# Expert weights loaded earlier through a new arena order, plus a reordered output-projection pipeline (SP, DVE and PE)

A Trainium2 kernel in raw Bass, reviewed for correctness before it was run.

## The reference

~~~python
import numpy as np
import jax
import jax.numpy as jnp
def _softmax(x, axis=-1):
    return jax.nn.softmax(x, axis=axis)
def _gelu(x):
    return jax.nn.gelu(x, approximate=True)
def _silu(x):
    return jax.nn.silu(x)
def _sigmoid(x):
    return jax.nn.sigmoid(x)
def _layernorm(x, axis=-1, eps=1e-05):
    m = jnp.mean(x, axis=axis, keepdims=True)
    v = jnp.var(x, axis=axis, keepdims=True)
    return (x - m) / jnp.sqrt(v + eps)
def _scatter_add(tgt, idx, src, axis=0):
    return tgt.at[idx].add(src)
def _segment_sum(src, seg, n):
    return jax.ops.segment_sum(src, seg, n)
kernel_name = 'mk_perceiver_d1_seqx_r8_1e314c'
def setup_inputs(seed: int=0):
    np.random.seed(seed)
    _w = jnp.asarray
    def _rec_inputs():
        import jax
        import jax.numpy as jnp
        _rk = jax.random.key(seed)
        x = 7.22e-05 + 1 * jax.random.normal(jax.random.fold_in(_rk, 1), (1, 128, 512), jnp.float32)
        _lenS = 128 - jax.random.randint(jax.random.fold_in(_rk, 7), (1,), 0, max(1, 128 // 4) + 1, jnp.int32)
        _lenS2 = 2048 - jax.random.randint(jax.random.fold_in(_rk, 8), (1,), 0, max(1, 2048 // 4) + 1, jnp.int32)
        _ctx_4096P = jax.random.normal(jax.random.fold_in(_rk, 11), (1, 16, 512), jnp.float32)
        _ctx_4096c = jax.random.dirichlet(jax.random.fold_in(_rk, 511), 0.3 * jnp.ones((16,), jnp.float32), (1, 2048))
        _ctx_4096t = jnp.einsum('bsk,bkd->bsd', _ctx_4096c, _ctx_4096P)
        _ctx_4096t = _ctx_4096t * jax.lax.rsqrt(jnp.mean(jnp.square(_ctx_4096t)) + 1e-12) * 0.953939
        ctx_4096 = 4.13588e-05 + 0.999923 * (_ctx_4096t + 0.3 * jax.random.normal(jax.random.fold_in(_rk, 611), (1, 2048, 512), jnp.float32))
        return (x, ctx_4096)
    x, ctx_4096 = _rec_inputs()
    def _L0_xattn_setup():
        import jax, jax.numpy as jnp
        import numpy as np
        DIM = 512
        NUM_HEADS = 32
        NUM_KV_HEADS = 8
        HEAD_DIM = DIM // NUM_HEADS
        KV_DIM = DIM // (NUM_HEADS // NUM_KV_HEADS)
        B, S = (1, 256)
        key = jax.random.key(seed)
        ks = jax.random.split(key, 7)
        w_scale = DIM ** (-0.5)
        return {'query': jax.random.normal(ks[0], (B, S, DIM), jnp.float32), 'key': jax.random.normal(ks[1], (B, S, DIM), jnp.float32), 'value': jax.random.normal(ks[2], (B, S, DIM), jnp.float32), 'Wq': jax.random.normal(ks[3], (DIM, DIM), jnp.float32) * w_scale, 'Wk': jax.random.normal(ks[4], (DIM, KV_DIM), jnp.float32) * w_scale, 'Wv': jax.random.normal(ks[5], (DIM, KV_DIM), jnp.float32) * w_scale, 'Wo': jax.random.normal(ks[6], (DIM, DIM), jnp.float32) * w_scale}
    _L0_xattn_all = _L0_xattn_setup()
    _L0_xattn_in = {k: v for k, v in _L0_xattn_all.items() if k in ('Wq', 'Wk', 'Wv', 'Wo')}
    del _L0_xattn_all
    def _L0_attn_setup():
        import jax, jax.numpy as jnp
        import numpy as np
        H_SIZE = 512
        NH = 128
        HD = 64
        SS = 128
        K = 4
        NG = 8
        CHUNK = 128
        INTER = NH * HD
        CONV_DIM = INTER + 2 * NG * SS
        PROJ = INTER + CONV_DIM + NH
        DT_MIN, DT_MAX = (0.001, 100.0)
        EPS = 1e-05
        GROUP = INTER // NG
        def _ssd(x, Bm, Cm, D, dt, dt_bias):
            Bsz, S, H, P = x.shape
            N = Bm.shape[-1]
            A = -jnp.arange(1, H + 1, dtype=jnp.float32)
            dt = jnp.clip(jax.nn.softplus(dt + dt_bias), DT_MIN, DT_MAX)
            rep = H // Bm.shape[2]
            Bh = jnp.repeat(Bm, rep, axis=2)
            Ch = jnp.repeat(Cm, rep, axis=2)
            nc, L = (S // CHUNK, CHUNK)
            xc = x.reshape(Bsz, nc, L, H, P)
            dtc = dt.reshape(Bsz, nc, L, H)
            Bc = Bh.reshape(Bsz, nc, L, H, N)
            Cc = Ch.reshape(Bsz, nc, L, H, N)
            dA = jnp.swapaxes(dtc, 2, 3) * A[None, None, :, None]
            cs = jnp.cumsum(dA, axis=-1)
            seg = cs[..., :, None] - cs[..., None, :]
            tri = jnp.tril(jnp.ones((L, L), dtype=bool))
            Lmat = jnp.where(tri, jnp.exp(seg), 0.0)
            xdt = xc * dtc[..., None]
            scores = jnp.einsum('bclhn,bcshn->bchls', Cc, Bc) * Lmat
            Ydiag = jnp.einsum('bchls,bcshp->bclhp', scores, xdt)
            decay_states = jnp.exp(cs[..., -1:] - cs)
            states = jnp.einsum('bclhn,bchl,bclhp->bchpn', Bc, decay_states, xdt)
            chunk_decay = jnp.exp(cs[..., -1])
            def step(carry, inp):
                st, cd = inp
                new = carry * cd[:, :, None, None] + st
                return (new, carry)
            st_seq = jnp.moveaxis(states, 1, 0)
            cd_seq = jnp.moveaxis(chunk_decay, 1, 0)
            init = jnp.zeros_like(st_seq[0])
            _, prev = jax.lax.scan(step, init, (st_seq, cd_seq))
            prev = jnp.moveaxis(prev, 0, 1)
            Yoff = jnp.einsum('bclhn,bchpn,bchl->bclhp', Cc, prev, jnp.exp(cs))
            Y = (Ydiag + Yoff).reshape(Bsz, S, H, P) + x * D[None, None, :, None]
            return Y
        key = jax.random.key(seed)
        ks = jax.random.split(key, 5)
        s = 0.02
        return {'hidden_states': jax.random.normal(ks[0], (1, 256, H_SIZE), jnp.float32), 'in_proj_w': jax.random.normal(ks[1], (PROJ, H_SIZE), jnp.float32) * s, 'conv_w': jax.random.normal(ks[2], (CONV_DIM, 1, K), jnp.float32) * 0.1, 'conv_b': jnp.zeros((CONV_DIM,), jnp.float32), 'dt_bias': jnp.ones((NH,), jnp.float32), 'D': jnp.ones((NH,), jnp.float32), 'norm_w': jnp.ones((INTER,), jnp.float32), 'out_proj_w': jax.random.normal(ks[3], (H_SIZE, INTER), jnp.float32) * s}
    _L0_attn_all = _L0_attn_setup()
    _L0_attn_in = {k: v for k, v in _L0_attn_all.items() if k in ('in_proj_w', 'conv_w', 'conv_b', 'dt_bias', 'D', 'norm_w', 'out_proj_w')}
    del _L0_attn_all
    def _L0_ffn_setup():
        import jax, jax.numpy as jnp
        import numpy as np
        TOP_K = 2
        key = jax.random.key(seed)
        k0, k1, k2 = jax.random.split(key, 3)
        B, S, D, H, E = (4, 256, 512, 512, 8)
        sc = 1.0 / np.sqrt(D).astype(np.float32)
        x = jax.random.normal(k0, (B, S, D), dtype=jnp.float32)
        W_gate = jax.random.normal(k1, (D, E), dtype=jnp.float32) * sc
        b_gate = jnp.zeros((E,), dtype=jnp.float32)
        W_e = jax.random.normal(k2, (E, D, H), dtype=jnp.float32) * sc
        b_e = jnp.zeros((E, H), dtype=jnp.float32)
        return {'x': x, 'W_gate': W_gate, 'b_gate': b_gate, 'W_e': W_e, 'b_e': b_e}
    _L0_ffn_all = _L0_ffn_setup()
    _L0_ffn_in = {k: v for k, v in _L0_ffn_all.items() if k in ('W_gate', 'b_gate', 'W_e', 'b_e')}
    del _L0_ffn_all
    return {'x': x, 'ctx_4096': ctx_4096, 'L0_xattn_Wq': _L0_xattn_in['Wq'], 'L0_xattn_Wk': _L0_xattn_in['Wk'], 'L0_xattn_Wv': _L0_xattn_in['Wv'], 'L0_xattn_Wo': _L0_xattn_in['Wo'], 'L0_attn_in_proj_w': _L0_attn_in['in_proj_w'], 'L0_attn_conv_w': _L0_attn_in['conv_w'], 'L0_attn_conv_b': _L0_attn_in['conv_b'], 'L0_attn_dt_bias': _L0_attn_in['dt_bias'], 'L0_attn_D': _L0_attn_in['D'], 'L0_attn_norm_w': _L0_attn_in['norm_w'], 'L0_attn_out_proj_w': _L0_attn_in['out_proj_w'], 'L0_ffn_W_gate': _L0_ffn_in['W_gate'], 'L0_ffn_b_gate': _L0_ffn_in['b_gate'], 'L0_ffn_W_e': _L0_ffn_in['W_e'], 'L0_ffn_b_e': _L0_ffn_in['b_e']}
def reference(x, ctx_4096, L0_xattn_Wq, L0_xattn_Wk, L0_xattn_Wv, L0_xattn_Wo, L0_attn_in_proj_w, L0_attn_conv_w, L0_attn_conv_b, L0_attn_dt_bias, L0_attn_D, L0_attn_norm_w, L0_attn_out_proj_w, L0_ffn_W_gate, L0_ffn_b_gate, L0_ffn_W_e, L0_ffn_b_e):
    import jax
    import jax.numpy as jnp
    def _L0_xattn_ref(query, key, value, Wq, Wk, Wv, Wo):
        import jax, jax.numpy as jnp
        import numpy as np
        DIM = 512
        NUM_HEADS = 32
        NUM_KV_HEADS = 8
        HEAD_DIM = DIM // NUM_HEADS
        KV_DIM = DIM // (NUM_HEADS // NUM_KV_HEADS)
        B, S = (1, 256)
        b, sq, _ = query.shape
        _, sk, _ = key.shape
        rep = NUM_HEADS // NUM_KV_HEADS
        q = (query @ Wq).reshape(b, sq, NUM_HEADS, HEAD_DIM).transpose(0, 2, 1, 3)
        k = (key @ Wk).reshape(b, sk, NUM_KV_HEADS, HEAD_DIM).transpose(0, 2, 1, 3)
        v = (value @ Wv).reshape(b, sk, NUM_KV_HEADS, HEAD_DIM).transpose(0, 2, 1, 3)
        k = jnp.repeat(k, rep, axis=1)
        v = jnp.repeat(v, rep, axis=1)
        scale = HEAD_DIM ** (-0.5)
        scores = jnp.einsum('bhqd,bhkd->bhqk', q, k) * scale
        probs = jax.nn.softmax(scores, axis=-1)
        out = jnp.einsum('bhqk,bhkd->bhqd', probs, v)
        out = out.transpose(0, 2, 1, 3).reshape(b, sq, DIM)
        return out @ Wo
    def _L0_attn_ref(hidden_states, in_proj_w, conv_w, conv_b, dt_bias, D, norm_w, out_proj_w):
        import jax, jax.numpy as jnp
        import numpy as np
        H_SIZE = 512
        NH = 128
        HD = 64
        SS = 128
        K = 4
        NG = 8
        CHUNK = 128
        INTER = NH * HD
        CONV_DIM = INTER + 2 * NG * SS
        PROJ = INTER + CONV_DIM + NH
        DT_MIN, DT_MAX = (0.001, 100.0)
        EPS = 1e-05
        GROUP = INTER // NG
        def _ssd(x, Bm, Cm, D, dt, dt_bias):
            Bsz, S, H, P = x.shape
            N = Bm.shape[-1]
            A = -jnp.arange(1, H + 1, dtype=jnp.float32)
            dt = jnp.clip(jax.nn.softplus(dt + dt_bias), DT_MIN, DT_MAX)
            rep = H // Bm.shape[2]
            Bh = jnp.repeat(Bm, rep, axis=2)
            Ch = jnp.repeat(Cm, rep, axis=2)
            nc, L = (S // CHUNK, CHUNK)
            xc = x.reshape(Bsz, nc, L, H, P)
            dtc = dt.reshape(Bsz, nc, L, H)
            Bc = Bh.reshape(Bsz, nc, L, H, N)
            Cc = Ch.reshape(Bsz, nc, L, H, N)
            dA = jnp.swapaxes(dtc, 2, 3) * A[None, None, :, None]
            cs = jnp.cumsum(dA, axis=-1)
            seg = cs[..., :, None] - cs[..., None, :]
            tri = jnp.tril(jnp.ones((L, L), dtype=bool))
            Lmat = jnp.where(tri, jnp.exp(seg), 0.0)
            xdt = xc * dtc[..., None]
            scores = jnp.einsum('bclhn,bcshn->bchls', Cc, Bc) * Lmat
            Ydiag = jnp.einsum('bchls,bcshp->bclhp', scores, xdt)
            decay_states = jnp.exp(cs[..., -1:] - cs)
            states = jnp.einsum('bclhn,bchl,bclhp->bchpn', Bc, decay_states, xdt)
            chunk_decay = jnp.exp(cs[..., -1])
            def step(carry, inp):
                st, cd = inp
                new = carry * cd[:, :, None, None] + st
                return (new, carry)
            st_seq = jnp.moveaxis(states, 1, 0)
            cd_seq = jnp.moveaxis(chunk_decay, 1, 0)
            init = jnp.zeros_like(st_seq[0])
            _, prev = jax.lax.scan(step, init, (st_seq, cd_seq))
            prev = jnp.moveaxis(prev, 0, 1)
            Yoff = jnp.einsum('bclhn,bchpn,bchl->bclhp', Cc, prev, jnp.exp(cs))
            Y = (Ydiag + Yoff).reshape(Bsz, S, H, P) + x * D[None, None, :, None]
            return Y
        Bsz, S, _ = hidden_states.shape
        proj = hidden_states @ in_proj_w.T
        gate, xBC, dt = jnp.split(proj, [INTER, INTER + CONV_DIM], axis=-1)
        xBC_t = jnp.swapaxes(xBC, 1, 2)
        conv = jax.lax.conv_general_dilated(xBC_t, conv_w, window_strides=(1,), padding=[(K - 1, 0)], feature_group_count=CONV_DIM)
        conv = conv + conv_b[None, :, None]
        xBC = jax.nn.silu(jnp.swapaxes(conv, 1, 2))
        x, Bm, Cm = jnp.split(xBC, [INTER, INTER + NG * SS], axis=-1)
        y = _ssd(x.reshape(Bsz, S, NH, HD), Bm.reshape(Bsz, S, NG, SS), Cm.reshape(Bsz, S, NG, SS), D, dt, dt_bias)
        y = y.reshape(Bsz, S, INTER)
        yg = y * jax.nn.silu(gate)
        yg_g = yg.reshape(Bsz, S, NG, GROUP)
        rstd = jax.lax.rsqrt(jnp.mean(jnp.square(yg_g), axis=-1, keepdims=True) + EPS)
        out = (yg_g * rstd).reshape(Bsz, S, INTER) * norm_w
        return out @ out_proj_w.T
    def _L0_ffn_ref(x, W_gate, b_gate, W_e, b_e):
        import jax, jax.numpy as jnp
        import numpy as np
        TOP_K = 2
        logits = x @ W_gate + b_gate
        _, top_idx = jax.lax.top_k(logits, TOP_K)
        y_all = jax.nn.relu(jnp.einsum('bsd,edh->bseh', x, W_e) + b_e)
        y = jnp.take_along_axis(y_all, top_idx[..., None], axis=2)
        return y.mean(axis=2)
    x = x + _L0_xattn_ref(_layernorm(x, axis=-1), ctx_4096, ctx_4096, L0_xattn_Wq, L0_xattn_Wk, L0_xattn_Wv, L0_xattn_Wo)
    x = x + _L0_attn_ref(_layernorm(x, axis=-1), L0_attn_in_proj_w, L0_attn_conv_w, L0_attn_conv_b, L0_attn_dt_bias, L0_attn_D, L0_attn_norm_w, L0_attn_out_proj_w)
    x = x + _L0_ffn_ref(_layernorm(x, axis=-1), L0_ffn_W_gate, L0_ffn_b_gate, L0_ffn_W_e, L0_ffn_b_e)
    return x
_drawn_inputs = setup_inputs
def setup_inputs(seed=0):
    import zlib
    import numpy as np
    out = dict(_drawn_inputs(seed))
    spreads = {'L0_attn_conv_b': (0.0, 0.1),
     'L0_attn_dt_bias': (1.0, 0.6),
     'L0_attn_D': (1.0, 0.2),
     'L0_attn_norm_w': (1.0, 0.2),
     'L0_ffn_b_gate': (0.0, 0.1),
     'L0_ffn_b_e': (0.0, 0.369)}
    factors = {}
    for name, (base, spread) in spreads.items():
        noise = np.random.default_rng([zlib.crc32(name.encode()), seed]).standard_normal(out[name].shape)
        drawn = base * np.exp(spread * noise) if base else spread * noise
        out[name] = jnp.asarray(drawn.astype(out[name].dtype))
    for name, factor in factors.items():
        out[name] = (out[name] * factor).astype(out[name].dtype)
    return out
~~~

## The kernel before

This version passed the check below.

Parts that the change does not touch are left out, as marked.

~~~python
from contextlib import ExitStack
import concourse.bass as bass
from concourse import mybir
F32 = mybir.dt.float32
BF16 = mybir.dt.bfloat16
F32R = mybir.dt.float32r
ALU = mybir.AluOpType
ACT = mybir.ActivationFunctionType
AX = mybir.AxisListType
P = 128
DM = 512
KC = DM // P
SK = 2048
HD = 16
KVH = 8
REP = 4
NKB = SK // P
KCOLS, QCOLS = SK, REP * P
SLOTS = 3
PAIRS = [(0, 0), (0, 1), (0, 2), (1, 0), (1, 1), (2, 0)]
KROWS = HD * len(PAIRS)
MROWS = 2
WARM = 9
KQ_LOADS = 12 * 16
KQ_EARLY = 12 * 16
KQ_REST = 6 * 16
SCALE = float(HD) ** -0.5
QN = 2
SBANKS = (4, 5, 7)
def score_bank(s, b):
    return SBANKS[(b + 2 * s) % 3]
NG = 8
GH = 16
GB = 8
HB = GB // 2
TAPS = 4
PADW = P + TAPS - 1
GROUP = GB * P
NPAR = 8
DT_MIN, DT_MAX = 0.001, 100.0
CPARTS = 3
NE = 8
EPS = 1e-5
C_ID, C_TRI, C_A, C_COMB, C_LT, C_END = 0, 128, 256, 384, 416, 480
def build(nc, d):
    ctx = ExitStack()
    with ctx:
        def sb(name, shape, dt=F32):
            return ctx.enter_context(nc.sbuf_tensor(name, shape, dt))
        def sem(name):
            return ctx.enter_context(nc.semaphore(name))
        res = sb("res", [P, DM])
        xn = sb("xn", [P, DM])
        xT = sb("xT", [P, KC, P])
        cst = sb("cst", [P, C_END])
# ... lines 56 to 71 left out
        ps = ctx.enter_context(nc.psum_tensor("ps", [P, 8, 512], F32))
# ... lines 73 to 87 left out
        nm = small[:, 24:28]
        mparts = small[:, 28:32].bitcast(BF16).rearrange("p (r c) -> p r c", c=2)
        rden = small[:, 32:64]
        lg = small[:, 64:72]
        rank = small[:, 72:80]
        wsel = small[:, 80:88]
        B = sb("arena_b", [P, 12288])
        with ExitStack() as early:
            wo = early.enter_context(nc.sbuf_tensor("wo", [P, GB * DM], F32))
            bc = early.enter_context(nc.sbuf_tensor("bc", [P, 2048], F32))
            wg = early.enter_context(nc.sbuf_tensor("wg", [P, GB, KC, P], F32))
            A = early.enter_context(nc.sbuf_tensor("arena_a", [P, 20480], F32))
        wo_l = sb("wo_low", [P, GB, DM], F32R)
        yw_h = sb("yw_high", [P, GB, P], F32R)
        yw_l = sb("yw_low", [P, GB, P], F32R)
        we_h = sb("we_high", [P, 2, KC, DM], F32R)
        wo_h = sb("wo_high", [P, GB, DM], F32R)
        with ExitStack() as early:
            we = early.enter_context(nc.sbuf_tensor("we", [P, NE, KC, DM], F32))
        we_l = sb("we_low", [P, NE, KC, DM], F32R)
        x_h, x_l = yw_h[:, 0:KC], yw_l[:, 0:KC]
        wc_v = wo[:, :].rearrange("p (b k f) -> p b k f", b=GB, k=KC)
        wo_v = wo[:, :].rearrange("p (b n) -> p b n", b=GB)
        def carve(arena, sizes):
            at, out = 0, []
            for n in sizes:
                out.append(arena[:, at:at + n])
                at += n
            assert at <= arena.shape[1], (at, arena.shape)
            return out
        ctx_s, woa_s, pvs_s, pb_s = carve(A, [4 * KC * 512, KC * DM, KVH * 512, 8 * 512])
        ctxT = ctx_s.rearrange("p (t k n) -> p t k n", t=4, k=KC)
        woa = woa_s.rearrange("p (k n) -> p k n", k=KC)
        pvs = pvs_s.rearrange("p (h n) -> p h n", h=KVH)
        pb = pb_s.rearrange("p (b n) -> p b n", b=8)
        resid = pb_s[:, 0:KCOLS + QCOLS]
        be_s = wx[:, :].rearrange("p b k f -> p (b k f)")
        be = be_s.rearrange("p (e n) -> p e n", e=NE)
        (wq_s, wk_s, wv_s, sp_s, kq_s, vw_s) = carve(
            B, [KC * DM, KC * P, KC * P, 3 * (KCOLS + QCOLS) // 2, SLOTS * (KCOLS + QCOLS) // 2,
                SLOTS * NKB * 32])
        wq = wq_s.rearrange("p (k n) -> p k n", k=KC)
        wk = wk_s.rearrange("p (k n) -> p k n", k=KC)
        wv = wv_s.rearrange("p (k n) -> p k n", k=KC)
        parts = sp_s.bitcast(BF16).rearrange("p (c n) -> p c n", c=3)
        kq = kq_s.bitcast(BF16).rearrange("p (s n) -> p s n", s=SLOTS)
        vall = bc[:, :].rearrange("p (b h c) -> p b h c", b=NKB, h=KVH)
        vw = vw_s.rearrange("p (s b c) -> p s b c", s=SLOTS, b=NKB)
        csb = wq_s[:, 0:2 * 512].rearrange("p (f n) -> p f n", f=2)
        otok = wq_s[:, 1024:1024 + DM]
        (pre_s, xs_s, xdt_s, em_s, sg_s, xd_s, yg_s, yw_s, cb_s) = carve(
            B, [GB * PADW, 1024, 1024, 2048, 1024, 1024, 1024, 1024, 1024])
        pre = pre_s.rearrange("p (b n) -> p b n", b=GB)
        xs = xs_s.rearrange("p (b n) -> p b n", b=GB)
        xdt = xdt_s.rearrange("p (h n) -> p h n", h=GH)
        em = em_s.rearrange("p (c h n) -> p c h n", c=4, h=4)
        sg = sg_s.rearrange("p (b n) -> p b n", b=GB)
        xd = xd_s.rearrange("p (b n) -> p b n", b=GB)
        yg = yg_s.rearrange("p (b n) -> p b n", b=GB)
        yw = yw_s.rearrange("p (b n) -> p b n", b=GB)
        bt = bc[:, 0:1024].rearrange("p (g n) -> p g n", g=NG)
# ... lines 149 to 158 left out
        ld_ctx = [sem(f"ld_ctx{t}") for t in range(4)]
        ld_par, ld_wdt, ld_wx, ld_wg, ld_wo, ld_we, ld_be = map(
            sem, ["ld_par", "ld_wdt", "ld_wx", "ld_wg", "ld_wo", "ld_we", "ld_be"])
        cs_stored, ld_cs, ld_csconst = sem("cs_stored"), sem("ld_cs"), sem("ld_csconst")
        ld_kq = [sem(f"ld_kq{s}") for s in range(SLOTS)]
        ld_kq_early, ld_ctx0 = sem("ld_kq_early"), [sem("ld_ctx0a"), sem("ld_ctx0b")]
        warm_set = sem("warm_set")
# ... lines 166 to 168 left out
        qk_psum, part1, residual, part2, part3 = map(sem, ["qk_psum", "part1", "residual", "part2", "part3"])
        v_psum, v_copied, vslot_ready = map(sem, ["v_psum", "v_copied", "vslot_ready"])
        row_scores, row_maxed, m_step, m_rows, m_copied = map(
            sem, ["row_scores", "row_maxed", "m_step", "m_rows", "m_copied"])
# ... lines 173 to 187 left out
        lg_psum, gate_step, e_psum, t_ready, r_ready, e_added = map(
            sem, ["lg_psum", "gate_step", "e_psum", "t_ready", "r_ready", "e_added"])
        halves = (slice(0, DM // 2), slice(DM // 2, DM))
        chunks = [(slice(512 * n, 512 * n + 512), n) for n in range(4)]
        chunks.insert(QN, (slice(KCOLS, KCOLS + QCOLS), 7))
        block = ctx.enter_context(nc.Block())
        @block.sync
        def _(sp):
# ... lines 196 to 205 left out
            def stack(i, cols, n, first, count, same, done):
                s = i % SLOTS
                rows = slice(HD * i, HD * i + HD)
                for c in range(count):
# ... lines 210 to 212 left out
            def stack_q(i, done):
                for n, count in ((0, 3), (3, 2), (5, 1)):
                    stack(i, slice(KCOLS, KCOLS + QCOLS), n, 0, count, same=False, done=done)
            def stack_k(i, done, cols=slice(0, KCOLS)):
                for n, part in ((0, 0), (3, 1), (5, 2)):
                    stack(i, cols, n, part, 3 - part, same=True, done=done)
            sp.wait_ge(part1, QN)
            sp.wait_ge(part2, QN)
            sp.wait_ge(part3, QN)
            stack_k(0, ld_kq_early, slice(0, KCOLS // 2))
            sp.wait_ge(part1, QN + 1)
            sp.wait_ge(part2, QN + 1)
            sp.wait_ge(part3, QN + 1)
            stack_q(0, ld_kq_early)
            sp.wait_ge(part1, 5)
            sp.wait_ge(part2, 5)
            sp.wait_ge(part3, 5)
            stack_k(0, ld_kq[0], slice(KCOLS // 2, KCOLS))
            for i in range(1, SLOTS):
                stack_q(i, ld_kq[i])
                stack_k(i, ld_kq[i])
            sp.dma_start(par[:], d["par"]).then_inc(ld_par, 16)
            sp.dma_start(dtb[:], d["dtb"].to_broadcast([P, P])).then_inc(ld_par, 16)
            sp.dma_start(bgate[:], d["bgate"].to_broadcast([P, NE])).then_inc(ld_par, 16)
            sp.dma_start(woa, d["woa"]).then_inc(ld_woa, 16)
            sp.dma_start(wdt[:], d["wdt"]).then_inc(ld_wdt, 16)
            sp.dma_start(wgate[:], d["wgate"]).then_inc(ld_wdt, 16)
            sp.dma_start(csl[:], d["csl"]).then_inc(ld_csconst, 16)
            sp.dma_start(csr[:], d["csr"]).then_inc(ld_csconst, 16)
            sp.dma_start(wg[:], d["wbc"][0]).then_inc(ld_wg, 16)
            for i in range(SLOTS, KVH):
                sp.wait_ge(scores, NKB * (i - 2))
                stack_q(i, ld_kq[i % SLOTS])
                stack_k(i, ld_kq[i % SLOTS])
                if i == SLOTS:
                    sp.dma_start(wc_v, d["wbc"][1]).then_inc(ld_wo, 16)
                if i == SLOTS + 1:
                    sp.dma_start(wx[:], d["wx"][0]).then_inc(ld_wx, 16)
            sp.wait_ge(proj_psum, 2)
            sp.dma_start(wg[:], d["wg"][0]).then_inc(ld_wg, 16)
            def stack_cs(g):
                sp.dma_start(csl[CPARTS:CPARTS + GH * CPARTS, :],
                             d["cs"][bass.ds(g * GH, GH)].rearrange("h c n -> (h c) n")).then_inc(ld_cs, 16)
                sp.dma_start(csr[0:CPARTS, :].rearrange("c (h n) -> c h n", h=GH),
                             d["cs"][bass.ds(g * GH, GH)].rearrange("h c n -> c h n")).then_inc(ld_cs, 16)
            sp.wait_ge(cs_step, 4)
            sp.dma_start(d["cs"], csparts).then_inc(cs_stored, 16)
            sp.wait_ge(cs_stored, 16)
            sp.wait_ge(ld_csconst, 32)
            stack_cs(0)
            sp.wait_ge(proj_psum, 4)
            sp.dma_start(wo_v, d["wout"][0]).then_inc(ld_wo, 16)
            def load_expert(e):
                sp.dma_start(we[:, bass.ds(e, 1)].rearrange("p o k n -> p (o k) n"),
                             d["we"][bass.ds(e, 1)].rearrange("o p k n -> (o p) k n")).then_inc(ld_we, 16)
            def reload(g, first=False, last=False):
                if not last:
                    sp.wait_ge(proj_psum, g * 2 + 6)
                    sp.dma_start(wx[:], d["wx"][bass.ds(g + 1, 1)].rearrange("o p b k f -> (o p) b k f")
                                 ).then_inc(ld_wx, 16)
                load_expert(g)
                if not first:
                    sp.wait_ge(o_psum, g)
                    sp.dma_start(wo_v, d["wout"][bass.ds(g, 1)].rearrange("o p b n -> (o p) b n")
                                 ).then_inc(ld_wo, 16)
                if not last:
                    sp.wait_ge(seg_psum, g * 4 + 4)
                    stack_cs(g + 1)
                    sp.wait_ge(gate_psum, g * 2 + 2)
                    sp.dma_start(wg[:], d["wg"][bass.ds(g + 1, 1)].rearrange("o p b k f -> (o p) b k f")
                                 ).then_inc(ld_wg, 16)
            reload(0, first=True)
            with sp.Fori(1, NG - 1) as g:
                reload(g)
            reload(NG - 1, last=True)
            sp.wait_ge(proj_psum, NG * 2 + 4)
            sp.dma_start(be_s, d["be"].to_broadcast([P, NE * DM])).then_inc(ld_be, 16)
            for h in range(2):
                sp.wait_ge(e_added, NE + h)
                sp.dma_start(d["out"][:, DM // 2 * h:DM // 2 * (h + 1)],
                             res[:, DM // 2 * h:DM // 2 * (h + 1)]).then_inc(stored, 16)
            sp.wait_ge(stored, 32)
        @block.gpsimd
        def _(pool):
            fills = [(neghalf, -0.5), (ones1, 1.0), (vw[:, :, :, HD:32], 1.0)]
            fills += [(kq[KROWS:KROWS + MROWS, s, 0:KCOLS], 1.0) for s in range(SLOTS)]
            def rstd_of(n):
                pool.wait_ge(ln_step, n * 4 + 3)
                pool.tensor_tensor(rstd, vareps, neghalf, ALU.pow).then_inc(rstd_ready, 1)
            for n, (what, value) in enumerate(fills):
                if n:
                    pool.wait_ge(const_set, n)
                if n == 1:
                    rstd_of(0)
                pool.memset(what, value).then_inc(const_set, 1)
            def v_slot(i, s):
                pool.tensor_copy(vw[:, s, :, 0:HD],
vall[:, :, i, :]).then_inc(vslot_ready, 1)
            pool.wait_ge(v_copied, 4)
            for i in range(SLOTS):
                v_slot(i, i)
            for i in range(SLOTS, KVH):
                pool.wait_ge(pv_groups, 4 * (i - SLOTS) + 4)
                v_slot(i, i % SLOTS)
            rstd_of(1)
            def conv_params(n):
                pool.tensor_copy(cpar[:], par[:, bass.ds(n, 1), :].rearrange("p o (b c) -> p (o b) c", c=NPAR)
                                 ).then_inc(cpar_set, 1)
            pool.wait_ge(ld_par, 48)
            def skip_term(g, first=False):
                pool.wait_ge(silu_done, g * 2 + 6)
                if not first:
                    pool.wait_ge(sqs_ready, g)
                dcol = par[:, bass.ds(g + 2, 1), :].rearrange("p o (b c) -> p (o b) c", c=NPAR)[:, :, 5:6]
                pool.tensor_tensor(xd, xs, dcol.to_broadcast([P, GB, P]), ALU.mult).then_inc(xd_ready, 1)
            def norm_weight(g, first=False):
                if not first:
                    pool.wait_ge(o_psum, g)
                for h in range(2):
                    pool.wait_ge(yg_ready, g * 2 + h + 1)
                    wcol = par[:, bass.ds(g + 2, 1), HB * NPAR * h:HB * NPAR * (h + 1)].rearrange(
                        "p o (b c) -> p (o b) c", c=NPAR)[:, :, 6:7]
                    at = slice(HB * h, HB * h + HB)
# ... lines 336 to 344 left out
            def group(g, first=False, last=False):
                if not first:
                    norm_weight(g - 1, first=isinstance(g, int) and g == 1)
                if not first:
                    weights_low(g - 1, 1)
# ... lines 350 to 368 left out
            def expert_low(e, s):
                pool.wait_ge(weh_ready, e * 2 + 1)
                pool.tensor_tensor(we_l[:, bass.ds(e, 1), 0:2].rearrange("p o k n -> p (o k) n"),
                                   we[:, bass.ds(e, 1), 0:2].rearrange("p o k n -> p (o k) n"),
                                   we_h[:, s, 0:2], ALU.subtract).then_inc(wel_pool, 1)
            for e in (0, 1):
# ... lines 375 to 379 left out
        def _(act):
# ... lines 381 to 387 left out
            for t in range(4):
                act.wait_ge(v_psum, t + 1)
                act.activation(vall[:, t * 4:t * 4 + 4], ps[:, 4 + t % 2, :].rearrange(
                    "p (b h c) -> p b h c", b=4, h=KVH), ACT.Copy).then_inc(v_copied, 1)
            def take_maxima(i, s):
                act.wait_ge(m_rows, i + 1)
                act.activation(kq[KROWS:KROWS + MROWS, s, KCOLS:],
                               ps[KROWS:KROWS + MROWS, score_bank((s + 2) % SLOTS, NKB), :], ACT.Copy).then_inc(m_copied, 1)
            def save_pv(i):
                act.wait_ge(pv_groups, i * 4 + 4)
                act.activation(pvs[:, bass.ds(i, 1)].rearrange("p o n -> p (o n)"), ps[:, 6, :],
                               ACT.Copy).then_inc(pv_saved, 1)
            def attend(i, s, first=False, last=False):
                for b in range(NKB):
                    if b == 2 and not first:
                        save_pv(i - 1)
                    if b == NKB - 1 and not last:
                        take_maxima(i + 1, (s + 1) % SLOTS)
                    act.wait_ge(scores, i * NKB + b + 1)
                    if not first or b >= 8:
# ... lines 408 to 411 left out
            with act.Fori(0, 2) as t:
                for u in range(3):
                    attend(t * 3 + (1 + u), (1 + u) % SLOTS)
            attend(KVH - 1, (KVH - 1) % SLOTS, last=True)
            save_pv(KVH - 1)
            act.wait_ge(dt_step, 2)
            act.activation(ez, nz, ACT.Exp).then_inc(dt_act, 1)
            act.wait_ge(dt_step, 3)
            act.activation(lnz, ez1, ACT.Ln).then_inc(dt_act, 1)
            def take(n, h, banks, cp, free=None):
                act.wait_ge(proj_psum, n * 2 + h + 1)
                if free is not None:
                    act.wait_ge(conv_step, free)
                act.activation(pre[:, HB * h:HB * h + HB, TAPS - 1:],
# ... lines 426 to 498 left out
            def expert_high(e, s, first=False):
                if not first:
                    act.wait_ge(e_psum, e - 1)
                for h in range(2):
                    act.activation(we_h[:, s, 2 * h:2 * h + 2],
                                   we[:, bass.ds(e, 1), 2 * h:2 * h + 2].rearrange("p o k n -> p (o k) n"),
                                   ACT.Copy).then_inc(weh_ready, 1)
            act.wait_ge(ld_we, 16 * NE)
            act.wait_ge(gate_psum, 2 * NG)
            for e in (0, 1):
# ... lines 509 to 511 left out
            act.activation(x_h, ps[:, 6, :].rearrange("p (k n) -> p k n", k=KC), ACT.Copy).then_inc(x_parts, 1)
            def expert(e, s, first=False, cols=slice(0, DM), h=0):
                act.wait_ge(t_ready, e + h + 1)
                if not first:
                    act.wait_ge(e_added, e - 1)
                act.activation(re_[:, s, cols], te[:, s, cols], ACT.Relu,
                               scale=wsel[:, bass.ds(e, 1)]).then_inc(r_ready, 1)
            for e in (0, 1):
                expert_high(e + 2, e)
# ... lines 521 to 531 left out
        def _(dve):
            def layer_norm(n):
# ... lines 534 to 536 left out
                dve.wait_ge(ln_step, n * 4 + 2)
                dve.tensor_scalar(vareps, small[:, 7:8], EPS, None, ALU.add).then_inc(ln_step, 1)
                dve.wait_ge(rstd_ready, n + 1)
                dve.tensor_scalar(xn[:], res[:], mean, rstd, ALU.subtract, ALU.mult).then_inc(ln_step, 1)
# ... lines 541 to 572 left out
            maxima(0, first=True)
            with dve.Fori(1, KVH) as i:
                maxima(i)
            for f in range(2):
# ... lines 577 to 605 left out
            dve.wait_ge(dt_act, 1)
            dve.tensor_scalar(ez1, ez, 1.0, None, ALU.add).then_inc(dt_step, 1)
            step(3)
            dve.tensor_scalar(dz, ez1, -1.0, 1e-30, ALU.add, ALU.max).then_inc(dt_step, 1)
# ... lines 610 to 666 left out
            def sum_squares(g, first=False):
                dve.wait_ge(sq_done, g + 1)
                if not first:
                    dve.wait_ge(ss_psum, g)
                dve.tensor_reduce(sqs[:], xd.rearrange("p b n -> p n b"), AX.X, ALU.add).then_inc(sqs_ready, 1)
            def operand_low(g):
                for h in range(2):
                    dve.wait_ge(ywh_ready, g * 2 + h + 1)
                    dve.tensor_tensor(yw_l[:, HB * h:HB * h + HB], yw[:, HB * h:HB * h + HB],
                                      yw_h[:, HB * h:HB * h + HB], ALU.subtract).then_inc(ywl_ready, 1)
            def weights_low(g, q):
                dve.wait_ge(woh_ready, g * 4 + 4)
                at = slice(2 * q, 2 * q + 2)
                dve.tensor_tensor(wo_l[:, at], wo_v[:, at], wo_h[:, at], ALU.subtract).then_inc(wol3_ready, 1)
            def group_variance(g):
                dve.wait_ge(ss_psum, g + 1)
                dve.tensor_scalar(gvar, ps[:, 7, 0:1], 1.0 / GROUP, EPS, ALU.mult, ALU.add).then_inc(gvar_ready, 1)
            def add_group(g):
                dve.wait_ge(grstd_ready, g + 1)
                dve.wait_ge(o_psum, g + 1)
                dve.scalar_tensor_tensor(res[:], ps[:, 6, :], grstd, res[:], ALU.mult, ALU.add).then_inc(o_added, 1)
            def times_dt(g):
                for h in range(2):
                    dve.wait_ge(xtok_psum, g * 2 + h + 1)
                    dve.tensor_tensor(
                        xdt[:, GB * h:GB * h + GB], ps[:, h, :].rearrange("p (n c) -> p n c", n=8),
                        dt[:, bass.ds(g * GH + GB * h, GB)].unsqueeze(2).to_broadcast([P, GB, 64]),
                        ALU.mult).then_inc(xdt_ready, 1)
            def group(g, first=False, second=False):
                if not first:
                    gated(g - 1, first=second)
                    weights_low(g - 1, 3)
                    sum_squares(g - 1, first=second)
                    operand_low(g - 1)
                if first:
                    conv(2, 0, par_v[:, 2])
                    masked_cb()
                    conv(2, 1, par_v[:, 2])
                    dve.wait_ge(cb_ready, 2)
                else:
                    for h in range(2):
                        conv(g + 2, h, cpar)
                    group_variance(g - 1)
                if first:
                    times_dt(g)
                for c in range(4):
                    dve.wait_ge(decay_done, g * 4 + c + 1)
                    dve.tensor_tensor(em[:, c], em[:, c], cbm[:, bass.ds(g, 1)].to_broadcast([P, 4, P]),
                                      ALU.mult).then_inc(em_ready, 1)
                if not first:
                    add_group(g - 1)
                    times_dt(g)
            group(0, first=True)
            group(1, second=True)
            with dve.Fori(2, NG) as g:
                group(g)
            gated(NG - 1)
            weights_low(NG - 1, 3)
            operand_low(NG - 1)
            sum_squares(NG - 1)
            weights_low(NG - 1, 2)
            def expert_low(e, s):
                dve.wait_ge(weh_ready, e * 2 + 2)
                dve.tensor_tensor(we_l[:, bass.ds(e, 1), 2:4].rearrange("p o k n -> p (o k) n"),
                                  we[:, bass.ds(e, 1), 2:4].rearrange("p o k n -> p (o k) n"),
                                  we_h[:, s, 2:4], ALU.subtract).then_inc(wel_dve, 1)
            group_variance(NG - 1)
# ... lines 734 to 756 left out
            dve.tensor_scalar(wsel, rank, 1.5, 0.5, ALU.is_lt, ALU.mult).then_inc(gate_step, 1)
            def add_bias(e, s, first=False, cols=slice(0, DM), h=0):
                dve.wait_ge(e_psum, e + h + 1)
                if not first:
                    dve.wait_ge(r_ready, e - 1)
                dve.tensor_tensor(te[:, s, cols], ps[:, s + h, cols],
                                  be[:, bass.ds(e, 1), cols].rearrange("p o n -> p (o n)"),
                                  ALU.add).then_inc(t_ready, 1)
            def add_expert(e, s, first=False, cols=slice(0, DM), h=0):
                dve.wait_ge(r_ready, e + h + 1)
                if not first:
# ... lines 768 to 788 left out
        def _(pe):
# ... lines 790 to 796 left out
            def project_k(t, ks=range(KC)):
                if t:
                    pe.wait_ge(ld_ctx[t], 16)
                for k in ks:
                    if t == 0 and k % 2 == 0:
                        pe.wait_ge(ld_ctx0[k // 2], 16)
                    last = pe.matmul(ps[:, t, :], wk[:, k], ctxT[:, t, k], start=k == 0, stop=k == KC - 1)
# ... lines 804 to 825 left out
            def project_v(t, b):
                if b == 0 and t >= 2:
                    pe.wait_ge(v_copied, t - 1)
                for k in range(KC):
                    last = pe.matmul(ps[:, 4 + t % 2, P * b:P * b + P], ctxT[:, t, k, P * b:P * b + P],
                                     wv[:, k], start=k == 0, stop=k == KC - 1)
                if b == 3:
                    last.then_inc(v_psum, 1)
            def rows(i, s, c, first=False):
                if not first:
# ... lines 836 to 849 left out
            def columns(i, s, b, first=False):
                if b == 0:
                    pe.wait_ge(m_copied, i + 1)
                if b == 2:
                    pass
                elif not (first and b < 3):
                    pe.wait_ge(probs, i * NKB + (b - 2 if b > 2 else b - 1))
                pe.matmul(ps[:, score_bank(s, b), :], kq[0:KROWS + MROWS, s, P * b:P * b + P],
                          kq[0:KROWS + MROWS, s, KCOLS:], start=True, stop=True).then_inc(scores, 1)
            def product(i, s, grp):
# ... lines 860 to 865 left out
                last.then_inc(pv_groups, 1)
            def quarter(i, s, grp, turns=None, ahead=True, maxima=True):
                n, c = (i + 1, 2 * grp + 2) if grp < 3 else (i + 2, 0)
                slot = (s + (1 if grp < 3 else 2)) % SLOTS
                first = isinstance(i, int) and i == 0
                columns(i, s, 4 * grp, first)
                columns(i, s, 4 * grp + 1, first)
# ... lines 873 to 876 left out
                if grp in (1, 2):
                    product(i, s, grp - 1)
                elif grp == 0 and not first:
                    product(i - 1, (s + 2) % SLOTS, 3)
                columns(i, s, 4 * grp + 2, first)
                if ahead and grp < 3:
                    rows(n, slot, c + 1)
                columns(i, s, 4 * grp + 3, first)
                if grp == 3 and maxima:
                    pe.wait_ge(probs, i * NKB + 14)
                    maxima_to_rows(i + 1, s)
                if grp == 3:
                    product(i, s, 2)
                if ahead and grp == 3:
                    rows(n, slot, c + 1)
            pe.wait_ge(const_set, 6)
# ... lines 893 to 909 left out
            pe.wait_ge(v_copied, 4)
            maxima_to_rows(0, SLOTS - 1)
            quarter(0, 0, 0)
            with pe.Fori(0, 2) as t:
                for u in range(3):
                    turns = t * KQ_LOADS + (KQ_LOADS * ((u + 2) // SLOTS + 1)
                                            - (KQ_LOADS - KQ_REST) * ((u + 2) % SLOTS == 0))
                    for grp in range(1, 4):
                        quarter(t * 3 + u, u, grp, turns)
                    quarter(t * 3 + (u + 1), (u + 1) % SLOTS, 0)
            for grp in range(1, 4):
                quarter(KVH - 2, (KVH - 2) % SLOTS, grp, ahead=grp < 3)
            def combine(f, js):
                pe.wait_ge(pv_saved, 4 * f + js[-1] + 1)
# ... lines 924 to 940 left out
            def project_attention(f):
# ... lines 942 to 944 left out
                if f:
                    last.then_inc(attn_psum, 1)
            i, s = KVH - 1, (KVH - 1) % SLOTS
            pe.wait_ge(row_maxed, 8 * KVH)
            quarter(i, s, 0, ahead=False)
            combine(0, (0, 1, 2, 3))
# ... lines 951 to 960 left out
            by_token(1)
            by_feature(1)
            project_attention(1)
            pe.wait_ge(ld_csconst, 32)
            keep_warm(14, 5)
            pe.wait_ge(ln_step, 8)
            transpose_xn(1, xn, 6)
            keep_warm(4, 5)
            pe.wait_ge(xt_copied, 2)
            pe.wait_ge(ld_wdt, 32)
            for k in range(KC):
                last = pe.matmul(ps[:, 7, 0:P], xT[:, k], wdt[:, k], start=k == 0, stop=k == KC - 1)
            last.then_inc(dt_psum, 1)
            def project(w, banks, done, halves=(0, 1)):
                for b in range(HB * halves[0], HB * halves[-1] + HB):
                    for k in range(KC):
                        last = pe.matmul(ps[:, banks + b // HB, P * (b % HB):P * (b % HB) + P],
                                         w[:, b, k], xT[:, k], start=k == 0, stop=k == KC - 1)
                    if b % HB == HB - 1:
                        last.then_inc(done, 1)
            pe.wait_ge(ld_wg, 16)
            project(wg, 0, proj_psum)
            pe.wait_ge(dt_step, 10)
            pe.matmul(ps[:, 7, P:2 * P], dA[:], tri, start=True, stop=True).then_inc(cs_psum, 1)
            pe.wait_ge(ld_wo, 16)
            project(wc_v, 2, proj_psum)
            def out_proj(g, first=False, between=None, last_group=False):
                if not first:
                    pe.wait_ge(o_added, g)
                for n in range(3):
                    if n == 1 and between is not None:
                        segments(between, (2, 3))
                    if n == (2 if last_group else 1):
                        pe.wait_ge(sqs_ready, g + 1)
                        pe.matmul(ps[:, 7, 0:1], sqs[:], ones1, start=True, stop=True).then_inc(ss_psum, 1)
                    for b in range(GB):
                        if n < 2 and b % HB == 0:
                            pe.wait_ge((ywh_ready, ywl_ready)[n], g * 2 + b // HB + 1)
                        if n == 0 and b % 2 == 0:
                            pe.wait_ge(woh_ready, g * 4 + b // 2 + 1)
                        if n == 2 and b == 6:
                            pe.wait_ge(wol3_ready, g + 1)
                        elif n == 2 and b == 4 and last_group:
                            pe.wait_ge(wol3_ready, g + 2)
                        elif n == 2 and b % 2 == 0:
                            pe.wait_ge(wol_ready, g * 3 + b // 2 + 1)
                        last = pe.matmul(ps[:, 6, :], (yw_l if n == 1 else yw_h)[:, b],
                                         (wo_l if n == 2 else wo_h)[:, b],
                                         start=n == 0 and b == 0, stop=n == 2 and b == GB - 1)
                last.then_inc(o_psum, 1)
            def segments(g, cs):
                for c in cs:
                    if c >= 2:
                        pe.wait_ge(clamped, g * 4 + c - 1)
                    pe.matmul(ps[:, 4 + c % 2, :], csl[:], csr[:, 512 * c:512 * c + 512],
                              start=True, stop=True).then_inc(seg_psum, 1)
            def gates(g, first=False, halves=(0, 1)):
                pe.wait_ge(ld_wg, g * 16 + 32)
                if first:
                    pe.wait_ge(tap_done, 16)
                else:
                    pe.wait_ge(sg_done, g * 2)
                project(wg, 2, gate_psum, halves)
            def group(g, first=False, second=False):
# ... lines 1025 to 1041 left out
                else:
                    pe.wait_ge(u_done, g * 2)
                    pe.wait_ge(ld_cs, g * 32 + 32)
                    segments(g, (0, 1))
                    out_proj(g - 1, first=second, between=g)
                for h in range(2):
                    pe.wait_ge(silu_done, g * 2 + h + 5)
# ... lines 1049 to 1073 left out
            keep_warm(4, 2)
            def expert(e, bank, s, first=False, cols=slice(0, DM)):
                if not first:
                    pe.wait_ge(t_ready, e - 1)
                for n in range(3):
                    for k in range(KC):
                        if n == 0 and k % 2 == 0:
                            pe.wait_ge(weh_ready, e * 2 + (k // 2 + 1))
                        if n == 2 and k % 2 == 0:
                            pe.wait_ge((wel_pool, wel_dve)[k // 2], e + 1)
                        w = we_l[:, bass.ds(e, 1), k, cols].rearrange("p o n -> p (o n)") if n == 2 else we_h[:, s, k, cols]
                        if first and e == 0 and k == 0 and n < 2:
                            pe.wait_ge(x_parts, n + 1)
                        last = pe.matmul(ps[:, bank, cols], (x_l if n == 1 else x_h)[:, k], w,
                                         start=n == 0 and k == 0, stop=n == 2 and k == KC - 1)
                last.then_inc(e_psum, 1)
            expert(0, 0, 0, first=True)
# ... lines 1091 to 1101 left out
def kernel(x, ctx_4096, L0_xattn_Wq, L0_xattn_Wk, L0_xattn_Wv, L0_xattn_Wo, L0_attn_in_proj_w,
# ... lines 1103 to 1115 left out
    cst[:, C_ID:C_ID + P] = np.eye(P)
    cst[:, C_TRI:C_TRI + P] = i[:, None] <= i[None, :]
    cst[:, C_A:C_A + P] = -(i[None, :] + 1.0)
    cst[:, C_COMB:C_COMB + HD] = (i % 32)[:, None] == np.arange(HD)[None, :]
    cst[:, C_COMB + HD:C_COMB + 32] = ((i % 32) == HD)[:, None]
    cst[:, C_LT:C_END] = np.tril(np.ones((NE, NE)), -1).ravel()[None, :]
    a["cst"] = cst
    csl = np.zeros((P, P), bf16)
# ... lines 1124 to 1127 left out
    a["csl"], a["csr"] = csl, csr.reshape(P, GH * P)
    a["x"] = np.asarray(x).reshape(P, DM)
    a["ctx"] = np.asarray(ctx_4096).reshape(4, 512, KC, P).transpose(0, 3, 2, 1)
    wq = np.asarray(L0_xattn_Wq).reshape(DM, KVH, REP, HD).transpose(0, 2, 1, 3).reshape(DM, DM)
    a["wq"] = by_partition(wq)
    a["wk"] = by_partition(np.asarray(L0_xattn_Wk))
# ... lines 1134 to 1141 left out
    a["wdt"] = by_partition(w[2 * inter + 2 * NG * P:].T)
    a["wout"] = np.asarray(L0_attn_out_proj_w).reshape(DM, NG, GB, P).transpose(1, 3, 2, 0)
    cols = np.zeros((P, NG + 2, GB, NPAR), f)
    order = list(range(NG, NG + 2)) + list(range(NG))
# ... lines 1146 to 1157 left out
    for name, v in a.items():
        v = np.ascontiguousarray(v)
        arrays[f"in_{name}"] = v
        d[name] = nc.dram_tensor(f"in_{name}", v.shape, mybir.dt.from_np(v.dtype), kind="ExternalInput").ap()
    d["cs"] = nc.dram_tensor("cs_parts", (P, CPARTS, P), BF16).ap()
    d["out"] = nc.dram_tensor("out", (1, P, DM), F32, kind="ExternalOutput").ap().rearrange("a b c -> (a b) c")
# ... lines 1164 to 1167 left out
~~~

## The change

The arena is carved in a new order, so that the context sits under experts 4 to 7 and an unused strip sits under expert 3. Five of the eight expert weight blocks can then be loaded during attention, once the context has been projected. The other three are loaded when their space is free, which takes these loads out of the per-group reload loop. In the state-space groups, DVE makes the low part of the operand before the sum of squares. PE moves the last two decay segments to just before the third pass of the output projection.

~~~diff
--- before.py
+++ after.py
@@ -114,9 +114,9 @@
                 out.append(arena[:, at:at + n])
                 at += n
             assert at <= arena.shape[1], (at, arena.shape)
             return out
-        ctx_s, woa_s, pvs_s, pb_s = carve(A, [4 * KC * 512, KC * DM, KVH * 512, 8 * 512])
+        woa_s, pvs_s, pb_s, _, ctx_s = carve(A, [KC * DM, KVH * 512, 8 * 512, 2048, 4 * KC * 512])
         ctxT = ctx_s.rearrange("p (t k n) -> p t k n", t=4, k=KC)
         woa = woa_s.rearrange("p (k n) -> p k n", k=KC)
         pvs = pvs_s.rearrange("p (h n) -> p h n", h=KVH)
         pb = pb_s.rearrange("p (b n) -> p b n", b=8)
@@ -239,16 +239,20 @@
             sp.dma_start(wgate[:], d["wgate"]).then_inc(ld_wdt, 16)
             sp.dma_start(csl[:], d["csl"]).then_inc(ld_csconst, 16)
             sp.dma_start(csr[:], d["csr"]).then_inc(ld_csconst, 16)
             sp.dma_start(wg[:], d["wbc"][0]).then_inc(ld_wg, 16)
+            def load_expert(e):
+                sp.dma_start(we[:, e], d["we"][e]).then_inc(ld_we, 16)
+            sp.wait_ge(v_psum, 4)
             for i in range(SLOTS, KVH):
                 sp.wait_ge(scores, NKB * (i - 2))
                 stack_q(i, ld_kq[i % SLOTS])
                 stack_k(i, ld_kq[i % SLOTS])
                 if i == SLOTS:
                     sp.dma_start(wc_v, d["wbc"][1]).then_inc(ld_wo, 16)
                 if i == SLOTS + 1:
                     sp.dma_start(wx[:], d["wx"][0]).then_inc(ld_wx, 16)
+                load_expert(i)
             sp.wait_ge(proj_psum, 2)
             sp.dma_start(wg[:], d["wg"][0]).then_inc(ld_wg, 16)
             def stack_cs(g):
                 sp.dma_start(csl[CPARTS:CPARTS + GH * CPARTS, :],
@@ -261,17 +265,13 @@
             sp.wait_ge(ld_csconst, 32)
             stack_cs(0)
             sp.wait_ge(proj_psum, 4)
             sp.dma_start(wo_v, d["wout"][0]).then_inc(ld_wo, 16)
-            def load_expert(e):
-                sp.dma_start(we[:, bass.ds(e, 1)].rearrange("p o k n -> p (o k) n"),
-                             d["we"][bass.ds(e, 1)].rearrange("o p k n -> (o p) k n")).then_inc(ld_we, 16)
             def reload(g, first=False, last=False):
                 if not last:
                     sp.wait_ge(proj_psum, g * 2 + 6)
                     sp.dma_start(wx[:], d["wx"][bass.ds(g + 1, 1)].rearrange("o p b k f -> (o p) b k f")
                                  ).then_inc(ld_wx, 16)
-                load_expert(g)
                 if not first:
                     sp.wait_ge(o_psum, g)
                     sp.dma_start(wo_v, d["wout"][bass.ds(g, 1)].rearrange("o p b n -> (o p) b n")
                                  ).then_inc(ld_wo, 16)
@@ -280,12 +280,15 @@
                     stack_cs(g + 1)
                     sp.wait_ge(gate_psum, g * 2 + 2)
                     sp.dma_start(wg[:], d["wg"][bass.ds(g + 1, 1)].rearrange("o p b k f -> (o p) b k f")
                                  ).then_inc(ld_wg, 16)
+            load_expert(0)
             reload(0, first=True)
             with sp.Fori(1, NG - 1) as g:
                 reload(g)
             reload(NG - 1, last=True)
+            for e in range(1, SLOTS):
+                load_expert(e)
             sp.wait_ge(proj_psum, NG * 2 + 4)
             sp.dma_start(be_s, d["be"].to_broadcast([P, NE * DM])).then_inc(ld_be, 16)
             for h in range(2):
                 sp.wait_ge(e_added, NE + h)
@@ -695,10 +698,10 @@
             def group(g, first=False, second=False):
                 if not first:
                     gated(g - 1, first=second)
                     weights_low(g - 1, 3)
+                    operand_low(g - 1)
                     sum_squares(g - 1, first=second)
-                    operand_low(g - 1)
                 if first:
                     conv(2, 0, par_v[:, 2])
                     masked_cb()
                     conv(2, 1, par_v[:, 2])
@@ -987,9 +990,9 @@
             def out_proj(g, first=False, between=None, last_group=False):
                 if not first:
                     pe.wait_ge(o_added, g)
                 for n in range(3):
-                    if n == 1 and between is not None:
+                    if n == 2 and between is not None:
                         segments(between, (2, 3))
                     if n == (2 if last_group else 1):
                         pe.wait_ge(sqs_ready, g + 1)
                         pe.matmul(ps[:, 7, 0:1], sqs[:], ones1, start=True, stop=True).then_inc(ss_psum, 1)
~~~

## The check

The check is the build for the chip, then a run in the instruction-level simulator with its race detector on. The run must end, and the outputs must be finite and agree with the reference within bounds. The ways it can end:

A. it passes
B. a data race: two accesses to the same memory (SBUF, PSUM or DRAM) that nothing orders, a PSUM bank conflict among them
C. a semaphore race: a wait that different increments can meet, or an increment or clear that is not ordered with a wait and can change what the wait sees
D. deadlock or hang: instructions wait on each other for ever, whether the build finds the cycle, the simulator stops, or the run times out
E. NaN or inf turns up in an output or on the way
F. wrong values: finite, but they differ from the reference by more than the check allows
G. a read of memory that was never written or still holds another tile's data, or an access out of bounds
H. the build refuses the kernel: no space, an operand or instruction that the hardware rules do not allow, or a check of the builder such as low-precision accumulation
I. the chip stops the program with an error

## The review, before the run

**Arena map.** The `early` tensors are freed and their space is reused at exact sizes. `wo_l` covers `wo`, `yw_h` and `yw_l` cover `bc`, `we_h` covers `wg`, `wo_h` covers A[0:4096], and `we` covers A[4096:20480]. Expert e is therefore A[4096+2048e : 6144+2048e].

The new carve gives woa 0:2048, pvs 2048:6144, pb 6144:10240, gap 10240:12288 and ctx 12288:20480. The sum is 20480, so the assert in `carve` holds. Expert 0 lies on pvs heads 4..7, experts 1 and 2 on pb, expert 3 on the gap, and experts 4..7 on ctx tiles 0..3.

**Experts 3..7 over ctx.** The readers of ctxT are `project_k` and `project_v` on PE. SP has already waited `part1`, `part2` and `part3` at 5, which needs every K projection. It now also waits `v_psum` at 4, which sits on the last matmul of the last V tile. PE completes matmuls in order, so all ctx reads are over. The ctx loads precede those reads through `ld_ctx`. Safe.

**Deadlock at that wait.** PE waits `v_copied` 4 before the first `quarter`, so `v_psum` 4 comes before any score. SP waits for scores next in any case. No cycle.

**Expert 0 over pvs 4..7.** `combine(1, …)` on PE reads these. SP has passed `sp.wait_ge(proj_psum, 4)`, and those increments follow `project_attention(1)` in PE order. Safe.

**Experts 1 and 2 over pb.** They are issued after `reload(NG - 1, last=True)`, long after the last `product`. Safe.

**wo_h over woa and pvs 0..3.** ACT rounds `wo`, whose first output weights SP loads only after `proj_psum` 4. PE has then finished woa and combine. Safe.

**Counts.** `load_expert` runs for 3..7, then 0, then 1 and 2: eight loads, each once, 128 in all. The visible consumer waits `ld_we` at `16 * NE` = 128, so the changed order does not matter. `we[:, e]` and `d["we"][e]` are both [128, 4, 512].

**DVE order.** `operand_low` waits only `ywh_ready`. The visible start of Pool's group runs `norm_weight(g - 1)` first, and that does not wait on `sqs_ready`. `skip_term` still waits `sqs_ready` before it overwrites xd. The earlier write of yw_l is safe against the previous group's PE reads, because DVE's own `add_group` waited `o_psum`. The tail already uses this order.

**Segments moved to n == 2.** This place deserves the least trust. PE now passes `sqs_ready` g and `ywl_ready` 2g, where it waits for group g-1's operands, before it issues segments 2 and 3 of group g.
- A cycle needs one of those two to depend on `seg_psum` 4g+3 or 4g+4.
- `ywl_ready` needs `ywh_ready` and DVE's earlier `woh_ready` 4g. Pass n == 0 already waits for both.
- `sqs_ready` needs `sq_done` g and the previous `ss_psum`.
- The code that raises `sq_done` is not shown. If ACT squared group g-1 only after clamping segment 2 of group g, the run would hang.
- The squares need only gated values, which are ready before yw_h, so a place ahead of the late clamps is the natural one.
- The `clamped` waits need only segments 0 and 1, issued before `out_proj`. The `wol_ready` waits still follow the segments.

**PSUM.** Segments use banks 4 and 5, the projection bank 6, the sum of squares bank 7. The Trainium skill's PSUM page says `first_mm` clears bits only in its own bank and quadrants, so bank 6 keeps accumulating correctly across the interruption. Bank 4 and 5 reuse remains guarded by `u_done` and `clamped`.

**SP reload.** `seg_psum` 4g+4 is still raised inside `out_proj(g - 1)`, so the waits in `reload(g)` stay satisfiable. The csl and csr rewrite still follows them.

**Numerics.** The operands and the pass order in bank 6 are unchanged.

**Residue.** The body of `keep_warm` and the ACT group order are hidden. A stray reader of ctxT there would be a race.

Chances: A 77%, B 7%, C 1%, D 9%, E 1%, F 2%, G 1%, H 1%, I 1%.

Forecast: A

## The result

The version passed the check.

## Which parts matter

Each of these was run through the same check:

- the change without its part at lines 118 to 118 (from `ctx_s, woa_s, pvs_s, pb_s = carve(A, [4 * KC * 512, KC * DM, KVH * 512`) of the kernel before: failed with a data race ("RaceCondition: Single-core race (core 0) / WRITE(we) without proper synchronization with prior op WRITE(arena_a) which is Activation instruction #35, but this WRITE is only synchronized with Activation instructions through #28. The current op is SDMA packets on HWDGE queue of SP (qSPDynamicHW) engines 0,1,2,3,4,5,6,7,8,9,10,11,12,13,14,15 (#74 on engine 0). / Prior Instruction I-583 : ACT Activation out=[dt.float32@arena_a_set:R[Activation_tmp_581][[20480, 128], [1, 512]]] in=[dt.float32@ps_set+3072:[[4096, 128], [1, 512]], 0, 1, 0] func=ActivationFuncti")
- the change without its part at lines 265 to 267 (from `def load_expert(e):`) of the kernel before: passed the check

## Why

**The arena order decides.** `we` begins at column 4096 of the space that `arena_a` had, so expert e covers 4096+2048e to 6144+2048e. In the new carve, woa is 0:2048, pvs 2048:6144, pb 6144:10240, the unnamed strip 10240:12288 and ctx 12288:20480. The five early loads, experts 3 to 7, therefore touch only the strip and the context.

In the old carve, ctx was 0:8192, woa 8192:10240, pvs 10240:14336 and pb 14336:18432. Experts 3 and 4 would then lie on pvs, and experts 5 and 6 on pb, while attention still uses both. The run with the old carve kept failed with a data race. A write to `we` from the SP queue met an ACT write to `arena_a` whose input is `ps` at 3072, which is bank 6. That matches `save_pv`, which copies `ps[:, 6, :]` into `pvs`. The waits `sp.wait_ge(scores, NKB * (i - 2))` do not order SP behind that copy.

**Experts 4 to 7 over the context.** The readers shown are `project_k` and `project_v`. SP has waited `part1`, `part2` and `part3` at 5, and now `sp.wait_ge(v_psum, 4)`. The scores wait appears to imply the V part already, because PE passes `pe.wait_ge(v_copied, 4)` before its first `quarter`. Whether the check passes without the new wait was not run.

**Experts 0, 1 and 2.** Expert 0 lies on pvs heads 4 to 7. It is issued after `sp.wait_ge(proj_psum, 4)`, and PE raises that count after `project_attention(1)`. Experts 1 and 2 lie on pb and are issued after the last `reload`. Moving expert 0 into the attention loop would put its write beside live heads, the same kind of fault as above (not run).

**Load count.** Eight loads give 8 × 16 = 128, and ACT waits `act.wait_ge(ld_we, 16 * NE)`. No consumer shown relies on a partial count, so the new order of experts is harmless. Keeping the old `load_expert` definition at lines 265 to 267 also passed. It rebinds the name after the five early calls and loads the same bytes for experts 0 to 2, so removing it is only tidying.

**Segments before the third pass.** In `out_proj(g - 1, …, between=g)`, PE now waits `sqs_ready` at g and `ywl_ready` up to 2g before it issues segments 2 and 3 of group g. On DVE, `group(g)` runs `operand_low(g - 1)` and `sum_squares(g - 1)` before the loop that waits `decay_done`, so both counts are raised first. `weights_low(g - 1, 3)`, which feeds `wol3_ready` for the third pass, also comes before that loop, and `add_group(g - 1)` comes after it.

Suppose `sum_squares` stood below the decay loop. PE would then wait at `sqs_ready` with segments 2 and 3 still ahead of it, while DVE waited for decays that appear to need them (not run). The passing run shows that the left-out code closes no such cycle.

**PSUM and values.** The segments write banks 4 and 5, and the open projection group stays in bank 6. Its three passes keep their order and operands.

**Not settled.** The DVE swap, the segment move and the `v_psum` wait were not run apart. The unnamed strip may not be needed for safety: without it, by arithmetic, experts 3 to 6 would cover the context and expert 7 free space (not run).

## On a chip

The segment matmuls start their own groups in banks 4 and 5 while a group is open in bank 6. The Trainium skill's "PSUM — Partial Sum Buffer" page reports from silicon that a first matmul clears bits only in its own bank and quadrants, so this should carry over. Whether the earlier loads and the later segments save time on a chip rests on nothing shown.

## The review in hindsight

The forecast was right. The deciding step was the column map: "Expert e is therefore A[4096+2048e : 6144+2048e]", set against the new carve and the point where SP issues each load. The run with the old carve kept raced, so the early loads as issued are not safe without the new carve.

There is one real gap, at the place called least trusted. The review left `sq_done` to a "natural" position in code not shown. It did not quote the half that was visible: on DVE, `sum_squares(g - 1)` and `operand_low(g - 1)` stand above the loop waiting `decay_done`, and `add_group(g - 1)` stands below it. That order closes the shown DVE side of the cycle by reading, and leaves open the code not shown, which includes what raises `sq_done`.

The review also gave the `v_psum` wait as what ends the V reads. Its deadlock paragraph did state that `v_psum` 4 comes before any score, through `v_copied`, but it did not draw from this that the `scores` wait appears to imply the new one.

## What to carry to other kernels

When a load is moved earlier into space that another tensor held, write out the column ranges of both layouts and name the last accessor of each range before judging the waits. Here the same early loads raced under the old carve and passed under the new one. A wait on one engine's progress, such as a score count, does not by itself order a load behind another engine's later copy.
